# A change to a kernel

A Trainium2 kernel in raw Bass. Each change is traced through the code before it is run; then its result is given, and at the end why.

## The inputs

The reference program's inputs, by name, type and shape:

~~~text
x: float32 [3327, 128]
adj: float32 [3327, 3327]
L0_gnn_W: float32 [128, 128]
L0_gnn_b: float32 [128]
L1_gnn_cmt_weight: float32 [4096, 1]
L1_gnn_W: float32 [128, 128]
L1_gnn_a1: float32 [128, 1]
L1_gnn_a2: float32 [128, 1]
L2_gnn_node_weight: float32 [256, 128]
L2_gnn_node_bias: float32 [128]
L2_gnn_edge_weight: float32 [128, 128]
L2_gnn_edge_bias: float32 [128]
L3_gnn_gat_W: float32 [3, 128, 128]
L3_gnn_gat_a: float32 [3, 256, 1]
L3_gnn_edge_Wih: float32 [384, 128]
L3_gnn_edge_Whh: float32 [384, 128]
L3_gnn_edge_bih: float32 [384]
L3_gnn_edge_bhh: float32 [384]
L3_gnn_node_Wih: float32 [384, 128]
L3_gnn_node_Whh: float32 [384, 128]
L3_gnn_node_bih: float32 [384]
L3_gnn_node_bhh: float32 [384]
~~~

## The kernel

This version passes the check below. Parts that the changes do not touch are left out, as marked.

~~~python
from contextlib import ExitStack
import concourse.bass as bass
from concourse import mybir
from concourse.alu_op_type import AluOpType as ALU
ACT = mybir.ActivationFunctionType
AX = mybir.AxisListType
F32, BF16, F16, F8, I8, I32 = (mybir.dt.float32, mybir.dt.bfloat16, mybir.dt.float16, mybir.dt.float8e4,
                               mybir.dt.int8, mybir.dt.int32)
N, F = 3327, 128
P = 128
TILES = -(-N // P)
NP = TILES * P
GROUPS = TILES // 2
GW = 2 * P
CHUNKS = GROUPS
CW = 2 * GW
TURNED = 6
PLAIN = TILES - TURNED
# ... lines 19 to 25 stand in the diff
FAR = -1e30
MAX_WIDTH = 512
# ... lines 28 to 34 stand in the diff
WINDOWS = 14
HW_ = HEADS * WINDOWS
ROUND64 = 1.5 * 2.0 ** 23
SPAN = 40.0
def program(nc, d, out):
    ctx = ExitStack()
    with ctx:
        def sb(name, shape, dt=F32):
            return ctx.enter_context(nc.sbuf_tensor(name, shape, dt))
        def sem(name):
            return ctx.enter_context(nc.semaphore(name))
        x = sb("x", [P, TILES, F])
        y = sb("y", [P, TILES, F])
        xT = sb("xT", [P, NP])
        es = sb("es", [P, TILES, F])
        es_flat = es[:].rearrange("p t f -> p (t f)")
        shared = sb("shared", [P, NP])
        ring = sb("ring", [P, CHUNKS, CW])
        ring_flat = ring[:].rearrange("p c w -> p (c w)")
        arena = sb("arena", [P, TILES * NP // 4])
        def piece(space, at, width):
            return space[:, at:at + width]
        pos8 = arena[:].bitcast(F8).rearrange("p (t n) -> p t n", t=TILES)
        E = [piece(arena, k * NP, NP) for k in range(3)]
        rows = [piece(arena, 3 * NP, NP), piece(ring_flat, 0, NP), piece(ring_flat, NP, NP)]
        half_ = lambda space, k: space[:, k * NP // 2:(k + 1) * NP // 2].bitcast(BF16)
# ... lines 61 to 67 stand in the diff
        mbc_general = [piece(arena, k * NP, NP) for k in (3, 4)]
        turned_general = piece(arena, 5 * NP, NP)
# ... lines 70 to 72 left out
        WH_END = TILES * P // 2
        oh = piece(shared, WH_END, TILES * HW_ // 2).bitcast(BF16).rearrange("p (q c) -> p q c", c=WINDOWS)
# ... lines 75 to 90 stand in the diff
        gscr, g6 = (piece(bench, k * 6 * TILES, 6 * TILES).rearrange("p (t r) -> p t r", r=6) for k in range(2))
        hb = sb("hb", [P, 2, F])
        ident = sb("ident", [P, P])
        nid = sb("nid", [P, P])
        ones = sb("ones", [P, P])
        selE4 = sb("selE4", [P, 4, 2 * HEADS])
        selE = sb("selE", [P, 2 * HEADS])
        lone = sb("lone", [P, 1])
        others = sb("others", [P, 1])
        W1x = sb("W1x", [P, F + 1])
        W0 = sb("W0", [P, F])
        W1 = sb("W1", [P, F])
        ub_flat = ub[:].rearrange("p a n -> p (a n)")
        W1T = piece(ub_flat, 0, F)
        gWT = piece(ub_flat, F, HEADS * F).rearrange("p (k f) -> p k f", k=HEADS)
# ... lines 106 to 113 stand in the diff
        epsc = sb("epsc", [P, 1])
        padded = hb[:, 1, 0:64]
# ... lines 116 to 118 left out
        gru = sb("gru", [P, 4, G3])
        gb = sb("gb", [P, 2, 4, F])
# ... lines 121 to 125 left out
        rs, sd, D, dg, mn, fin, less_gap, rz = (cols[:, k, :] for k in range(8))
# ... lines 127 to 132 left out
        fm = few[:, 10:12]
        fr = sb("fr", [2, 4])
        row = sb("row", [1, 4])
        flag = sb("flag", [1, 4], I32)
# ... lines 137 to 150 left out
        ps = ctx.enter_context(nc.psum_tensor("ps", [P, 8, MAX_WIDTH], F32))
# ... lines 152 to 156 left out
        def Z0(par):
            return ps[:, (7, 0)[par], 0:GW].rearrange("p (a f) -> p a f", a=2)
        def GT(par):
            return ps[:, 4 + 2 * par:6 + 2 * par, :]
        V_kept = nc.dram_tensor("V_kept", [P, NP], F32, kind="Internal").ap()
# ... lines 162 to 191 stand in the diff
        root = sem("root")
        sd_done = sem("sd_done")
        D_done = sem("D_done")
        xs_done = sem("xs_done")
# ... lines 196 to 207 left out
        scored = sem("scored")
        scores_out = sem("scores_out")
# ... lines 210 to 217 stand in the diff
        exp1_part = sem("exp1_part")
        q1_part = sem("q1_part")
# ... lines 220 to 309 left out
        late_spaces = [one_space, LateCell(shared[:, NP // 2:NP // 2 + 8 * F], one_space),
                       LateCell(es_flat[:, 16 * F:24 * F], one_space)]
# ... lines 312 to 346 stand in the diff
        RP_ACT, FIRST = 5, 4
        PARTS = [(0, FIRST * MAX_WIDTH), (FIRST * MAX_WIDTH, NP)]
# ... lines 349 to 370 left out
        def either(eng, section, which, ready=None):
# ... lines 372 to 380 left out
        def ge(eng, s, value):
            if not isinstance(value, int) or value > 0:
                eng.wait_ge(s, value)
# ... lines 384 to 399 left out
        def _(sp):
            early = [(dst, d[name]) for dst, name in ((W0[:], "W0"), (W1[:], "W1"), (W1T, "W1T"), (a1, "a12"))]
# ... lines 402 to 404 left out
            for e in range(2):
                late += [(gb[:, e, 1:4].rearrange("p a f -> p (a f)"), d["gbi"][e:e + 1].to_broadcast([P, G3])),
# ... lines 407 to 445 stand in the diff
                sp.dma_start(dst, src).then_inc(late_in, 16)
            def layer2(general):
                if general:
                    for t in range(TILES):
# ... lines 450 to 454 left out
                        sp.dma_start(EL[0], d["adj"][t // 2, :, t % 2]).then_inc(gl_in, 16)
# ... lines 456 to 528 left out
        def _(pool):
# ... lines 530 to 594 left out
            def heads(general):
                if general:
                    return
                for n in range(HEADS * TILES):
                    t = n % TILES
                    pool.wait_ge(row_in[n % 3], (n // 3 + 1) * 16)
                    cut = row_at(n)[:, t * P:(t + 1) * P]
                    g_.tensor_tensor(cut, cut, nid[:], ALU.mult).then_inc(row_cut, 1)
            either(pool, heads, 2)
            for g in range(GROUPS):
                w = three_spaces[g % 3]
                pool.wait_ge(n_done, GROUPS + g + 1)
                g_.tensor_tensor(w.hm, x[:, 2 * g:2 * g + 2], w.n, ALU.subtract).then_inc(hm_done, 1)
        @block.scalar
        def _(act):
            A_ = nc.scalar.activation
            def copy_u(g):
                act.wait_ge(last_block, g // 2 + 1)
                ge(act, z_done, 2 + g - 1)
                A_(ub[:, g % 2, 0:GW], ps_flat[:, g * GW:(g + 1) * GW], ACT.Copy).then_inc(u_out, 1)
# ... lines 615 to 619 left out
            def roots(n, lo, hi):
                act.wait_ge(mv_done, n + 1)
                A_(std[:, lo:hi], var[:, lo:hi], ACT.Sqrt, bias=epsc[:], scale=1 / F).then_inc(root, 1)
            def turn_copy(n, b, bank, sums=None):
                o_, w = BLOCKS[b]
                act.wait_ge(turned, n + 1)
                if sums is None:
                    A_(xT[:, o_:o_ + w], ps[:, bank, 0:w], ACT.Copy).then_inc(xT_done, 1)
                    return
                real = min(w, N - o_)
                op = A_(xT[:, o_:o_ + real], ps[:, bank, 0:real], ACT.Copy, accum_out=sums[:, b:b + 1])
# ... lines 631 to 658 stand in the diff
                    dot(g - 3)
# ... lines 660 to 663 left out
            def row_scores(b):
                o_, w = BLOCKS[b]
                act.wait_ge(f1_done, b + 1)
                A_(rp[:, o_:o_ + w], ps[:, b, 0:w], ACT.Relu, bias=spans[:, 0:1]).then_inc(rp_done, 1)
            for b in range(NB):
                turn_copy(b, b, TURN1[b], xs7)
                if b == 2:
                    act.wait_ge(small, GAP_READY)
# ... lines 672 to 677 left out
            def layer2(general):
                if general:
                    for b, (o_, w) in enumerate(BLOCKS):
                        act.wait_ge(gl_mm, b + 1)
                        A_(shared[:, o_:o_ + w], ps[:, b, 0:w], ACT.Copy).then_inc(gl_bc, 1)
# ... lines 683 to 844 left out
            def node():
# ... lines 846 to 852 left out
                for g in range(GROUPS):
                    act.wait_ge(u7_done, g + 1)
                    ge(act, g3_done, GROUPS + g - 1)
                    A_(ub[:, g % 2, 0:GW], NU(g % 2), ACT.Copy, scale=1.0 / HEADS).then_inc(u7_out, 1)
# ... lines 857 to 864 left out
                act.wait_ge(small, OUT_READY)
                for t in range(OUT_VE, TILES):
                    A_(x[:, t], y[:, t], ACT.Identity, scale=rstd[:, t:t + 1], bias=diff[:, t:t + 1]).then_inc(x_rest, 1)
# ... lines 868 to 872 left out
        def _(pe):
            mm = nc.tensor.matmul
            pe.sem_inc(z_done, 2)
            pe.wait_ge(consts, CONSTS)
# ... lines 877 to 886 stand in the diff
                for tt in range(2):
                    last = mm(Z(par)[:, tt], lhsT=ub[:, par, tt * P:(tt + 1) * P], rhs=w, start=True, stop=True)
                last.then_inc(z_done, 1)
            def turn(first, before, banks):
                for b, (o_, w) in enumerate(BLOCKS):
                    pe.wait_ge(x_done, first + (o_ + w) // P)
                    if b >= len(banks):
                        pe.wait_ge(xT_done, before + b + 1 - len(banks))
# ... lines 895 to 949 stand in the diff
            keep_busy(3, xT[:, 0:MAX_WIDTH], 5)
            def spread_f1(b):
                o_, w = BLOCKS[b]
                pe.wait_ge(xT_done, b + 1)
                mm(ps[:, b, 0:w], lhsT=w12[:, 0:1].to_broadcast([P, P]), rhs=xT[:, o_:o_ + w], start=True, stop=True).then_inc(f1_done, 1)
            for b, (o_, w) in enumerate(BLOCKS):
# ... lines 956 to 958 left out
                for q in range(w // P):
                    last = nc.tensor.transpose(ps[:, TURN1[b], q * P:(q + 1) * P], x[:, o_ // P + q], ident[:])
# ... lines 961 to 970 stand in the diff
            def layer2(general):
                if general:
                    pe.wait_ge(gl_pre, 1)
                    mm(ps[:, 7, 0:P], lhsT=ones[:], rhs=hb[:, 0], start=True, stop=True).then_inc(gl_row, 1)
# ... lines 975 to 1028 left out
            def heads_vectors():
                pe.wait_ge(late_in, W_LATE)
# ... lines 1031 to 1037 stand in the diff
                        pe.wait_ge(u2_out, b + 1)
                        if negative:
                            pe.wait_ge(un_out, b + 1)
                        if b == 0:
                            pe.wait_ge(z_out, 2 + 2 * GROUPS)
                            pe.wait_ge(small, V6_READY)
                        ge(pe, z2_out, b - 1)
                        parts = [(ub, 0), (upb, 1)] + ([(unb, 2)] if negative else [])
                        for tt, t in enumerate(tiles_of(b)):
                            for k, (u, w) in enumerate(parts):
                                last = mm(ps[:, 6 + b % 2, tt * P:(tt + 1) * P], lhsT=u[:, b % 2, tt * P:(tt + 1) * P],
                                          rhs=W2[:, w], start=(k == 0), stop=(k == len(parts) - 1))
                        last.then_inc(z2_done, 1)
                    for n, b, t, o_, w in chunks():
# ... lines 1052 to 1063 left out
                        first, final = t == 0, t == TILES - 1
# ... lines 1065 to 1255 left out
                def node():
                    def node_gates(g):
# ... lines 1258 to 1264 left out
                        for tt in range(2):
# ... lines 1266 to 1269 left out
                            last = mm(gt[:, F:4 * F], lhsT=ut, rhs=gru[:, 2], start=False, stop=True)
                        last.then_inc(g3_done, 1)
                    for g in range(GROUPS):
# ... lines 1273 to 1275 left out
                        for tt in range(2):
                            last = nc.tensor.transpose(NU(g % 2)[:, tt * P:(tt + 1) * P], es[:, g * 2 + tt], ident[:])
# ... lines 1278 to 1297 left out
        def _(ve):
            v = nc.vector
            steps = [0]
            def step(ins):
                ins.then_inc(small, 1)
                steps[0] += 1
                ve.wait_ge(small, steps[0])
            ve.sem_inc(z_out, 2)
            step(v.memset(epsc[:], EPS))
# ... lines 1307 to 1313 stand in the diff
                step(v.tensor_tensor(W1x[:, 0:F], W1[:], ps[:, 7, P:2 * P], ALU.subtract))
# ... lines 1315 to 1321 stand in the diff
                step(v.tensor_tensor(gru[:, 3], gru[:, 3], ps[:, 6, P:P + G3], ALU.subtract))
                check(steps[0], V6_READY)
# ... lines 1324 to 1328 left out
                step(v.tensor_scalar(state_weights[:, G3:], state_weights[:, G3:], lone[:], None, ALU.mult))
                step(v.tensor_scalar(others[:], lone[:], -1.0, 1.0, ALU.mult, ALU.add))
# ... lines 1331 to 1337 stand in the diff
                step(v.tensor_scalar(w2_sum, w2_sum, -1.0, None, ALU.mult))
            def tile(a, t):
                return a[:, bass.ds(t, 1)].rearrange("p o f -> p (o f)")
            def column(a, t):
# ... lines 1342 to 1412 stand in the diff
                    op = v.bn_stats(stats[:, 2 * g + tt], y[:, 2 * g + tt])
# ... lines 1414 to 1434 left out
            def split_x(c):
                cut = slice(2 * c, 2 * c + 2)
                ve.wait_ge(x_done, TILES + 2 * c + 2)
                v.tensor_copy(x16[:, cut, 0], x[:, cut]).then_inc(x16_done, 1)
                ve.wait_ge(x16_done, 2 * c + 1)
                v.tensor_tensor(x16[:, cut, 1], x[:, cut], x16[:, cut, 0], ALU.subtract).then_inc(x16_done, 1)
            def column_scores(t):
# ... lines 1442 to 1448 left out
                    step(v.tensor_scalar(nf2, f2, -1.0, None, ALU.mult))
                if t == 5:
# ... lines 1451 to 1463 stand in the diff
                    v.tensor_scalar(flag[0:1, 1:2], row[0:1, 2:3], SPAN, None, ALU.is_le)
                    v.scalar_tensor_tensor(flag[0:1, BOTH:BOTH + 1], row[0:1, 2:3], SPAN, flag[0:1, 0:1], ALU.is_le,
                                           ALU.min).then_inc(flag_ready, 1)
# ... lines 1467 to 1955 left out
                node()
            either(ve, heads_and_node, 2)
# ... lines 1958 to 1963 stand in the diff
FR_READY = 21
# ... lines 1965 to 1980 left out
def kernel(**inputs):
# ... lines 1982 to 1987 left out
    adj = np.pad(get("adj"), ((0, pad), (0, pad)))
    adjT = adj.T
# ... lines 1990 to 1992 left out
    arrays = {
# ... lines 1994 to 1999 stand in the diff
        "W1": get("L1_gnn_W"),
# ... lines 2001 to 2019 left out
~~~

## The check

Each version is built for the chip and then run in the instruction-level simulator with its race detector on. The run must end, and the outputs must be finite and agree with the reference within bounds. A version can fail by a data race, a semaphore race, a deadlock, NaN or inf, wrong values, a read of memory that it has not written, or a refusal by the build. The simulator fills memory that was never written with NaN and refuses most reads of bytes that still belong to an earlier tile.

## Change 1, to the kernel above

~~~diff
--- before.py
+++ after.py
@@ -19,7 +19,9 @@
 SC = TURNED * P
 MC = NP - SC
 PITCH = NP // 4
-NAT_STEPS = 24
+STRIP_TILES = TURNED
+TAIL = 3
+LAST_STEPS = TILES - TAIL
 HEADS = 3
 ALPHA = 0.2
 EPS = 1e-5
@@ -28,7 +30,6 @@
 BLOCKS = [(o, min(MAX_WIDTH, NP - o)) for o in range(0, NP, MAX_WIDTH)]
 NB = len(BLOCKS)
 BT = MAX_WIDTH // P
-HALF = 3 * MAX_WIDTH
 G3 = 3 * F
 VR = 6 * HEADS
 WIN = 128.0
@@ -61,7 +62,9 @@
         tops = [half_(shared, 0), half_(arena, 8), half_(arena, 9)]
         below = [half_(arena, 10 + k) for k in range(3)]
         UT = shared
-        nat = [shared[:], es_flat, xT[:], y[:].rearrange("p t f -> p (t f)")]
+        nat = [shared[:], xT[:]]
+        y_flat = y[:].rearrange("p t f -> p (t f)")
+        S = piece(y_flat, 0, MC)
         turned_tile = [piece(ring_flat, 0, NP), piece(ring_flat, NP, NP)]
         EL = [es_flat, turned_tile[1], turned_tile[0], shared[:]]
         rp = xT
@@ -75,16 +78,16 @@
         WS = WH_END + TILES * HW_ // 2
         T3, tw, dl, a0 = (piece(shared, WS + k * BT * HW_, BT * HW_) for k in range(4))
         ub = sb("ub", [P, 2, MAX_WIDTH])
-        thrown = sb("thrown", [P, NP])
+        spare = sb("spare", [P, MC + MC // 2])
+        trash = piece(spare, MC, MC // 2).bitcast(BF16)
         upb = piece(es_flat, 0, 2 * MAX_WIDTH).rearrange("p (a n) -> p a n", a=2)
         unb = piece(es_flat, 16 * F, 2 * MAX_WIDTH).rearrange("p (a n) -> p a n", a=2)
         binned = unb
         bench = sb("bench", [P, 4 * GW])
         stage = piece(bench, 2 * GW, 2 * GW).rearrange("p (a n) -> p a n", a=2)
-        w2_diag = piece(bench, 2 * GW, P)
-        scaled = piece(bench, 0, 4 * P).rearrange("p (a n) -> p a n", a=4)
+        scaled = piece(bench, 0, 8 * P).rearrange("p (a n) -> p a n", a=8)
         hb4 = piece(bench, 0, BT * F).rearrange("p (a f) -> p a f", a=BT)
-        summed0 = piece(bench, 2 * GW, BT * F).rearrange("p (a f) -> p a f", a=BT)
+        summed0 = piece(bench, GW, BT * F).rearrange("p (a f) -> p a f", a=BT)
         nm16 = piece(bench, 2 * GW, 2 * GW).bitcast(F16).rearrange("p (a n) -> p a n", a=2)[:, :, 0:MAX_WIDTH]
         Q78 = TILES * HEADS
         raw, e_, dd, idx, ctr, tt_, r1, r2, v_ = (piece(bench, k * Q78, Q78) for k in range(9))
@@ -106,8 +109,10 @@
         a1 = piece(ub_flat, 4 * F, 2)
         ga = piece(ub_flat, 4 * F + 2, 2 * HEADS).rearrange("p (k a) -> p k a", a=2)
         b2_two = piece(ub_flat, 5 * F, 2 * F).rearrange("p (k f) -> p k f", k=2)
+        quarters = piece(ub_flat, 5 * F, 2 * F).rearrange("p (k f) -> p k f", k=2)
+        w2_diag = piece(ub_flat, 7 * F, F)
         w2_row = hb[:, 1]
-        yw = piece(ring_flat, 0, NP).rearrange("p (t f) -> p t f", t=TILES)
+        yw = shared[:].rearrange("p (t f) -> p t f", t=TILES)
         w12 = sb("w12", [P, 2])
         W2 = sb("W2", [P, 3, F])
         gW = sb("gW", [P, HEADS, F])
@@ -162,30 +167,27 @@
         points_kept = nc.dram_tensor("points_kept", [HEADS, NP], BF16, kind="Internal").ap()
         weights_in = sem("weights_in")
         x_in = sem("x_in")
-        w2_spread = sem("w2_spread")
+        side_product = sem("side_product")
         yw_done = sem("yw_done")
         dot_done = sem("dot_done")
         gl_pre = sem("gl_pre")
         gl_row = sem("gl_row")
         late_in = sem("late_in")
         consts = sem("consts")
-        wprod = sem("wprod")
-        late_prod = sem("late_prod")
-        nat_in = [sem(f"nat_in{k}") for k in range(4)]
-        nat_used = sem("nat_used")
+        strips_in = [sem(f"strips_in{n}") for n in range(STRIP_TILES)]
+        nat_in = [sem("nat_in0"), sem("nat_in1")]
         pos_done = sem("pos_done")
-        tile_in = [sem("tile_in0"), sem("tile_in1")]
+        added = sem("added")
+        tile_in = [sem(f"tile_in{k}") for k in range(4)]
         tile_used = sem("tile_used")
-        rows_turned = sem("rows_turned")
-        last_half = sem("last_half")
-        strip_act = sem("strip_act")
-        strip_ve = sem("strip_ve")
+        kept_used = sem("kept_used")
+        quarter_out = sem("quarter_out")
+        row_total = sem("row_total")
         last_block = sem("last_block")
         summed = sem("summed")
         checked = sem("checked")
         diag_done = sem("diag_done")
         small = sem("small")
-        flag_row = sem("flag_row")
         flag_ready = sem("flag_ready")
         ring_in = [sem(f"ring_in{c}") for c in range(CHUNKS)]
         ring_free = sem("ring_free")
@@ -210,8 +212,6 @@
         picked = sem("picked")
         picked_out = sem("picked_out")
         f1_done = sem("f1_done")
-        span_turned = sem("span_turned")
-        span_spread = sem("span_spread")
         rp_done = sem("rp_done")
         rp_rest = sem("rp_rest")
         low1_part = sem("low1_part")
@@ -312,35 +312,37 @@
         LATE_AT = [3, 9, 15]
         three_spaces = [Cells(ring_flat[:, 16 * F * n:16 * F * (n + 1)]) for n in range(3)]
         state_weights = gb[:, 1].rearrange("p a f -> p (a f)")
-        WEIGHTS_A_TILE, WEIGHTS_PE, WEIGHTS_VE = 4, 8, 9
+        WEIGHTS_A_TILE, WEIGHTS_AT, W2_AT = 4, 8, 12
+        W1_PRODUCTS, W2_SPREAD, FLAG_ROW, SPAN_TURNED, SPAN_SPREAD, LATE_PRODUCTS = range(1, 7)
         OUT_VE, OUT_MID = 14, 20
         CONSTS = 6 + 2 * WINDOWS
         W_EARLY, W_LATE = 16 * 5, 16 * 13
         gru_flat = gru[:].rearrange("p a f -> p (a f)")
         arena_rows = arena[:].rearrange("p (t w) -> p t w", t=TILES)
+        gb_flat = gb[:].rearrange("p e a f -> p (e a f)")
+        aside_strips = {0: piece(gru_flat, 0, SC), 22: piece(gru_flat, SC, SC), 1: piece(gb_flat, 0, SC), 2: piece(y_flat, MC, SC)}
         def strip(t):
-            return piece(gru_flat, 0, SC) if t == 0 else piece(arena, (t - 1) * PITCH, SC)
-        CUTS = [list(range(t, min(t + 4, TILES))) for t in range(1, TILES, 4)]
-        CUTS[-1].append(0)
-        CUT_ACT, CUT_VE = (0,), (1, 2, 3, 4, 5, 6)
+            if t in aside_strips:
+                return aside_strips[t]
+            return piece(spare, (t - 23) * SC, SC) if t > 22 else piece(arena, (t - 1) * PITCH, SC)
         below_zero = less_gap
-        def cut_bank(n, q):
-            return (n * len(CUTS) + q) % 8
-        def cut_copied(eng, c):
-            n, q = divmod(c, len(CUTS))
-            if q in CUT_ACT:
-                eng.wait_ge(strip_act, n * len(CUT_ACT) + CUT_ACT.index(q) + 1)
-            else:
-                eng.wait_ge(strip_ve, n * len(CUT_VE) + CUT_VE.index(q) + 1)
-        def strip_parts(n, q):
-            at = (TURNED - 1 - n) * P
-            full = [t for t in CUTS[q] if t]
-            source = ps[:, cut_bank(n, q), :].rearrange("p (a f) -> p a f", f=P)
-            yield arena_rows[:, full[0] - 1:full[-1], at:at + P], source[:, 0:len(full)]
-            if len(full) < len(CUTS[q]):
-                yield strip(0)[:, at:at + P], source[:, len(full)]
-        def scanned_until(s):
-            return min(TILES, TURNED + max(0, (s + 1) * PLAIN // NAT_STEPS))
+        tile_space = [piece(ring_flat, 0, MC), piece(ring_flat, NP, MC), piece(es_flat, 0, MC), piece(spare, 0, MC)]
+        SLOT = [(0, 1, 2)[s % 3] if s < 8 else (3, 2, 0, 1)[s % 4] for s in range(TILES)]
+        SLOT_BEFORE = [max((j for j in range(s) if SLOT[j] == SLOT[s]), default=None) for s in range(TILES)]
+        def tile_count(s):
+            return 16 * SLOT[:s + 1].count(SLOT[s])
+        def nat_width(t):
+            return min(t + 3, TILES) * P
+        def added_width(t):
+            return min(t - 2, PLAIN) * P
+        def total_count(n):
+            return 2 * n + 2 if n < STRIP_TILES else STRIP_TILES + n + 1
+        def tile_checked(s):
+            return s + 1 if s < STRIP_TILES else 2 * s + 1
+        def strip_checked(s):
+            return STRIP_TILES + s + 1 if s < STRIP_TILES else 2 * s + 2
+        def columns_added(t):
+            return TILES - (t + 3)
         R2 = 0
         R3 = R2 + NB * TILES
         RELU_TILES = list(range(2, TILES, 3))
@@ -407,39 +409,53 @@
                          (stage[:, e], d["gbh"][e:e + 1, F:].to_broadcast([P, 2 * F])),
                          (gb[:, e, 0], d["gbh"][e:e + 1, 0:F].to_broadcast([P, F]))]
             assert 16 * len(early) == W_EARLY and 16 * len(late) == W_LATE
+            def strip_load(n):
+                at = (TURNED - 1 - n) * P
+                src = d["adjC"][n]
+                ends = gru_flat[:, 0:2 * SC].rearrange("p (a w) -> p a w", a=2)
+                two = src.rearrange("p (a b) f -> p a b f", a=2)
+                for dst, src_ in ((arena_rows[:, 2:21, at:at + P], src[:, 3:22]),
+                                  (spare[:, 0:3 * SC].rearrange("p (a w) -> p a w", a=3)[:, :, at:at + P], src[:, 23:26]),
+                                  (ends[:, 0, at:at + P], src[:, 0]), (ends[:, 1, at:at + P], src[:, 22]),
+                                  (strip(1)[:, at:at + P], src[:, 1]), (strip(2)[:, at:at + P], src[:, 2])):
+                    sp.dma_start(dst, src_).then_inc(strips_in[n], 16)
             def nat_load(n):
-                if n >= 4:
-                    sp.wait_ge(nat_used, n - 3)
-                    sp.wait_ge(rows_turned, min(n - 3, TURNED) * len(CUTS))
-                    if n - 4 >= TURNED:
-                        sp.wait_ge(checked, n - 3 - TURNED)
-                    else:
-                        sp.wait_ge(summed, n - 3)
                 t = TILES - 1 - n
-                sp.dma_start(nat[n % 4], d["adj"][t // 2, :, t % 2]).then_inc(nat_in[n % 4], 16)
+                if n == STRIP_TILES + 1:
+                    sp.wait_ge(x_in, 32)
+                if n >= STRIP_TILES + 2:
+                    sp.wait_ge(diag_done, 2 * (n - 2) + 1)
+                sp.dma_start(nat[n % 2][:, 0:nat_width(t)], d["adj"][t // 2, :, t % 2, 0:nat_width(t)]).then_inc(nat_in[n % 2], 16)
             def tile_load(s):
-                cut = HALF if s == TILES - 1 else MC
-                sp.dma_start(turned_tile[s % 2][:, 0:cut], d["adjR"][TILES - 1 - s, :, 0:cut]).then_inc(tile_in[s % 2], 16)
-                if cut < MC:
-                    sp.dma_start(turned_tile[s % 2][:, cut:MC], d["adjR"][TILES - 1 - s, :, cut:MC]).then_inc(last_half, 16)
+                before = SLOT_BEFORE[s]
+                if s == 8:
+                    sp.wait_ge(kept_used, STRIP_TILES - 1)
+                    sp.wait_ge(checked, strip_checked(STRIP_TILES - 1))
+                    sp.wait_ge(pos_done, STRIP_TILES + 1)
+                if before is not None:
+                    sp.wait_ge(tile_used, before + 1)
+                    sp.wait_ge(checked, tile_checked(before))
+                    sp.wait_ge(pos_done, before + 1)
+                    sp.wait_ge(added, before + 1)
+                sp.dma_start(tile_space[SLOT[s]], d["adjR"][TILES - 1 - s, :, 0:MC]).then_inc(tile_in[SLOT[s]], 16)
             sp.sem_inc(ring_free, CHUNKS)
-            for n in range(4):
-                nat_load(n)
-            nat_load(4)
-            nat_load(5)
-            sp.dma_start(x[:], d["x"]).then_inc(x_in, 16)
+            strip_load(0)
+            sp.dma_start(x[:, PLAIN:], d["x"][:, PLAIN:]).then_inc(x_in, 16)
+            strip_load(1)
             tile_load(0)
+            strip_load(2)
             tile_load(1)
-            loaded = TURNED
-            for s in range(TILES):
-                if s >= 2:
-                    sp.wait_ge(tile_used, s - 1)
-                    sp.wait_ge(pos_done, s - 1)
-                    tile_load(s)
-                while loaded < min(TILES, scanned_until(s - 2) + (2, 2, 3)[s] if s < 3 else scanned_until(s - 2) + 4):
-                    nat_load(loaded)
-                    loaded += 1
-                for dst, src in early[WEIGHTS_A_TILE * (s - 2):WEIGHTS_A_TILE * (s - 1)] if s >= 2 else []:
+            strip_load(3)
+            tile_load(2)
+            strip_load(4)
+            strip_load(5)
+            tile_load(3)
+            sp.dma_start(x[:, 0:PLAIN], d["x"][:, 0:PLAIN]).then_inc(x_in, 16)
+            for s in range(4, TILES):
+                if s + 2 < TILES:
+                    nat_load(s + 2)
+                tile_load(s)
+                for dst, src in early[WEIGHTS_A_TILE * (s - 5):WEIGHTS_A_TILE * (s - 4)] if s >= 5 else []:
                     sp.dma_start(dst, src).then_inc(weights_in, 16)
             sp.wait_ge(y_done, GROUPS)
             for dst, src in late:
@@ -631,28 +647,56 @@
                 if real < w:
                     op = A_(xT[:, o_ + real:o_ + w], ps[:, bank, real:w], ACT.Copy)
                 op.then_inc(xT_done, 1)
+            def quarter_copy(n):
+                act.wait_ge(row_total, 2 * n + 1)
+                A_(quarters[:, n % 2], ps[:, 7, n % 2 * P:(n % 2 + 1) * P], ACT.Copy).then_inc(quarter_out, 1)
+            def row_root(n):
+                t = TILES - 1 - n
+                act.wait_ge(row_total, total_count(n))
+                total = ps[:, 7, 2 * P + 2 * t:2 * P + 2 * t + 1]
+                if n < STRIP_TILES:
+                    A_(sd[:, t:t + 1], total, ACT.Sqrt, bias=ones[:, 0:1], scale=1 / 32).then_inc(sd_done, 1)
+                else:
+                    act.wait_ge(summed, n - STRIP_TILES + 1)
+                    A_(sd[:, t:t + 1], total, ACT.Sqrt, bias=rs[:, t:t + 1]).then_inc(sd_done, 1)
             def row_sums(n):
                 t = TILES - 1 - n
-                act.wait_ge(nat_in[n % 4], (n // 4 + 1) * 16)
-                if n == 0:
-                    act.wait_ge(consts, 1)
-                if n > TURNED:
-                    act.wait_ge(checked, n - TURNED)
-                A_(thrown[:], nat[n % 4], ACT.Copy, accum_out=rs[:, t:t + 1]).then_inc(summed, 1)
-                act.wait_ge(summed, n + 1)
-                A_(sd[:, t:t + 1], rs[:, t:t + 1], ACT.Sqrt, bias=ones[:, 0:1]).then_inc(sd_done, 1)
-                if n >= TURNED:
-                    A_(thrown[:], nat[n % 4], ACT.Relu, scale=-1.0, accum_out=below_zero[:, t:t + 1]).then_inc(checked, 1)
-            def strip_copies(n):
-                for q in CUT_ACT:
-                    act.wait_ge(rows_turned, n * len(CUTS) + q + 1)
-                    for dst, src in strip_parts(n, q):
-                        op = A_(dst, src, ACT.Copy)
-                    op.then_inc(strip_act, 1)
-            for n in range(TILES):
-                row_sums(n)
-                if n < TURNED:
-                    strip_copies(n)
+                act.wait_ge(nat_in[n % 2], (n - STRIP_TILES) // 2 * 16 + 16)
+                part = nat[n % 2][:, 0:nat_width(t)]
+                A_(part, part, ACT.Copy, accum_out=rs[:, t:t + 1]).then_inc(summed, 1)
+            def tile_check(s):
+                t = TILES - 1 - s
+                act.wait_ge(tile_in[SLOT[s]], tile_count(s))
+                ge(act, checked, tile_checked(s) - 1)
+                A_(trash, tile_space[SLOT[s]], ACT.Relu, scale=-1.0, accum_out=below_zero[:, t:t + 1]).then_inc(checked, 1)
+            def strip_check(s):
+                t = TILES - 1 - s
+                act.wait_ge(checked, strip_checked(s) - 1)
+                A_(trash[:, 0:SC], strip(t), ACT.Relu, scale=-1.0, accum_out=mn[:, t:t + 1]).then_inc(checked, 1)
+            act.wait_ge(consts, 1)
+            quarter_copy(0)
+            row_root(0)
+            quarter_copy(1)
+            row_root(1)
+            tile_check(0)
+            for s in range(1, STRIP_TILES - 1):
+                quarter_copy(s + 1)
+                row_root(s + 1)
+                if s == STRIP_TILES - 2:
+                    row_sums(s + 2)
+                    row_root(s + 2)
+                tile_check(s)
+            for s in range(STRIP_TILES - 1, TILES):
+                if s + 2 < TILES:
+                    row_sums(s + 2)
+                    row_root(s + 2)
+                tile_check(s)
+                if s == STRIP_TILES - 1:
+                    for n in range(STRIP_TILES):
+                        act.wait_ge(strips_in[n], 96)
+                        strip_check(n)
+                else:
+                    strip_check(s)
             for g in range(GROUPS):
                 copy_u(g)
                 if g >= 3:
@@ -877,10 +921,10 @@
             def weight_products():
                 pe.wait_ge(weights_in, W_EARLY)
                 mm(ps[:, 7, 0:2], lhsT=W1T, rhs=a1, start=True, stop=True)
-                mm(ps[:, 7, P:2 * P], lhsT=lone[:].to_broadcast([P, P]), rhs=W1[:], start=True, stop=True).then_inc(wprod, 1)
+                mm(ps[:, 7, P:2 * P], lhsT=lone[:].to_broadcast([P, P]), rhs=W1[:], start=True, stop=True).then_inc(side_product, 1)
             def spread_w2():
                 pe.wait_ge(small, DIAG_READY)
-                mm(ps[:, 7, 3 * P:4 * P], lhsT=ones[:], rhs=w2_diag, start=True, stop=True).then_inc(w2_spread, 1)
+                mm(ps[:, 7, 3 * P:4 * P], lhsT=ones[:], rhs=w2_diag, start=True, stop=True).then_inc(side_product, 1)
             def product(seq, g, par, w, Z):
                 pe.wait_ge(u_out, seq * GROUPS + g + 1)
                 pe.wait_ge(z_out, seq * GROUPS + g + (2 if is_(g, 0) else 1))
@@ -895,55 +939,88 @@
                     for q in range(w // P):
                         last = nc.tensor.transpose(ps[:, banks[b % len(banks)], q * P:(q + 1) * P], x[:, o_ // P + q], ident[:])
                     last.then_inc(turned, 1)
-            def turn_rows(n):
-                pe.wait_ge(nat_in[n % 4], (n // 4 + 1) * 16)
-                for q, tiles in enumerate(CUTS):
-                    c = n * len(CUTS) + q
-                    if c >= 8:
-                        cut_copied(pe, c - 8)
-                    for k, t in enumerate(tiles):
-                        last = nc.tensor.transpose(ps[:, cut_bank(n, q), k * P:(k + 1) * P], nat[n % 4][:, t * P:(t + 1) * P], ident[:])
-                    last.then_inc(rows_turned, 1)
-            for n in range(TURNED):
-                turn_rows(n)
-            pe.wait_ge(strip_act, TURNED * len(CUT_ACT))
-            pe.wait_ge(strip_ve, TURNED * len(CUT_VE))
-            for s in range(TILES):
+            def quarter_sums(n):
+                at = (TURNED - 1 - n) * P
+                pe.wait_ge(strips_in[n], 96)
+                ge(pe, sd_done, n)
+                for q in range(TILES):
+                    part = 32 * (q % 4)
+                    last = mm(ps[part:part + 32, 7, n % 2 * P:(n % 2 + 1) * P], lhsT=ones[:, 0:32], rhs=strip(q)[:, at:at + P],
+                              start=(q < 4), stop=(q >= TILES - 4))
+                last.then_inc(row_total, 1)
+            def total(n):
+                t = TILES - 1 - n
+                ge(pe, sd_done, n)
+                if n == WEIGHTS_AT + 2:
+                    pe.wait_ge(small, W1_READY)
+                if n == W2_AT + 2:
+                    pe.wait_ge(small, W2_READY)
+                if n < STRIP_TILES:
+                    pe.wait_ge(quarter_out, n + 1)
+                    rows_ = quarters[:, n % 2]
+                else:
+                    pe.wait_ge(added, columns_added(t))
+                    rows_ = S[:, t * P:(t + 1) * P]
+                mm(ps[:, 7, 2 * P + 2 * t:2 * P + 2 * t + 2], lhsT=rows_, rhs=ones[:, 0:2], start=True, stop=True).then_inc(row_total, 1)
+            def column(s, b, start=False, stop=False):
                 t = TILES - 1 - s
-                first, final = s == 0, s == TILES - 1
-                if s == WEIGHTS_PE:
+                o_, w = BLOCKS[b]
+                at = t % BT * P
+                def itself():
+                    mm(ps[:, b, at:at + P], lhsT=scaled[:, s % 8], rhs=ident[:], start=False, stop=False)
+                if not start and t // BT == b:
+                    itself()
+                moving = strip(t)[:, o_ - MC:o_ - MC + w] if o_ >= MC else tile_space[SLOT[s]][:, o_:o_ + w]
+                op = mm(ps[:, b, 0:w], lhsT=scaled[:, s % 8], rhs=moving, start=start, stop=stop)
+                if start and t // BT == b:
+                    itself()
+                return op
+            quarter_sums(0)
+            total(0)
+            quarter_sums(1)
+            for s in range(LAST_STEPS):
+                if s < STRIP_TILES - 1 and s:
+                    quarter_sums(s + 1)
+                if s == WEIGHTS_AT:
+                    pe.wait_ge(sd_done, s + 2)
                     weight_products()
-                if s == WEIGHTS_VE + 3:
+                if s == W2_AT:
+                    pe.wait_ge(sd_done, s + 2)
                     spread_w2()
+                if s == STRIP_TILES - 1:
+                    for k in range(STRIP_TILES - 1):
+                        column(k, 5, start=(k == 0)).then_inc(kept_used, 1)
                 pe.wait_ge(xs_done, s + 1)
-                if final:
+                for k, b in enumerate((6, 0, 1, 2, 3, 4) if s < STRIP_TILES - 1 else (5, 6, 0, 1, 2, 3, 4)):
+                    if b == 0:
+                        pe.wait_ge(tile_in[SLOT[s]], tile_count(s))
+                    op = column(s, b, start=(s == 0))
+                    if b == 4:
+                        op.then_inc(tile_used, 1)
+                    if k == 2:
+                        if s < STRIP_TILES - 1:
+                            total(s + 1)
+                        if s >= STRIP_TILES - 2:
+                            total(s + 2)
+                    if k == 5 and s == LAST_STEPS - 1:
+                        total(s + 3)
+            for b in range(NB):
+                for s in range(LAST_STEPS, TILES):
+                    if b == 0:
+                        pe.wait_ge(xs_done, s + 1)
+                        pe.wait_ge(tile_in[SLOT[s]], tile_count(s))
+                    op = column(s, b, stop=(s == TILES - 1))
+                op.then_inc(last_block, 1)
+                if b == 0:
                     pe.wait_ge(small, MIN_READY)
-                    mm(ps[0:1, 7, 2 * P:3 * P], lhsT=fin[:, 0:1], rhs=ident[:], start=True, stop=True).then_inc(flag_row, 1)
-                for b in (0, 1, 2, 3, 4, 5, 6) if final else (5, 6, 0, 1, 2, 3, 4):
-                    o_, w = BLOCKS[b]
-                    at = t % BT * P
-                    def itself():
-                        mm(ps[:, b, at:at + P], lhsT=scaled[:, s % 4], rhs=ident[:], start=False, stop=False)
-                    if b == 0:
-                        pe.wait_ge(tile_in[s % 2], (s // 2 + 1) * 16)
-                    if final and o_ == HALF:
-                        pe.wait_ge(last_half, 16)
-                    if not first and t // BT == b:
-                        itself()
-                    moving = strip(t)[:, o_ - MC:o_ - MC + w] if o_ >= MC else turned_tile[s % 2][:, o_:o_ + w]
-                    op = mm(ps[:, b, 0:w], lhsT=scaled[:, s % 4], rhs=moving, start=first, stop=final)
-                    if final:
-                        op.then_inc(last_block, 1)
-                    elif b == 4:
-                        op.then_inc(tile_used, 1)
-                    if first and t // BT == b:
-                        itself()
-                    if final and b:
-                        if b == 1:
-                            pe.wait_ge(flag_ready, 1)
-                        product(0, b - 1, (b - 1) % 2, W0[:], Z0)
-            for g in range(NB - 1, GROUPS):
-                product(0, g, g % 2, W0[:], Z0)
+                    pe.wait_ge(sd_done, TILES)
+                    mm(ps[0:1, 7, 2 * P:3 * P], lhsT=fin[:, 0:1], rhs=ident[:], start=True, stop=True).then_inc(side_product, 1)
+                if b == 1:
+                    pe.wait_ge(flag_ready, 1)
+                if b:
+                    for g in (2 * b - 2, 2 * b - 1):
+                        product(0, g, g % 2, W0[:], Z0)
+            product(0, GROUPS - 1, (GROUPS - 1) % 2, W0[:], Z0)
             def keep_busy(bank, rhs, times):
                 for _ in range(times):
                     mm(ps[:, bank, :], lhsT=ident[:], rhs=rhs, start=True, stop=True)
@@ -961,10 +1038,10 @@
                 last.then_inc(turned, 1)
                 if b == 1:
                     pe.wait_ge(small, FM_READY)
-                    nc.tensor.transpose(ps[0:2, 7, P:2 * P], fm, ident[:]).then_inc(span_turned, 1)
+                    nc.tensor.transpose(ps[0:2, 7, P:2 * P], fm, ident[:]).then_inc(side_product, 1)
                 if b == 2:
                     pe.wait_ge(small, FR_READY)
-                    mm(ps[:, 7, 2 * P:2 * P + 2], lhsT=ones[0:2, :], rhs=fr[:, 2:4], start=True, stop=True).then_inc(span_spread, 1)
+                    mm(ps[:, 7, 2 * P:2 * P + 2], lhsT=ones[0:2, :], rhs=fr[:, 2:4], start=True, stop=True).then_inc(side_product, 1)
                 if b:
                     spread_f1(b - 1)
             spread_f1(NB - 1)
@@ -1031,7 +1108,7 @@
                 pe.wait_ge(z_out, 2 + 2 * GROUPS)
                 for k in range(HEADS):
                     mm(ps[:, 6, 2 * k:2 * k + 2], lhsT=gWT[:, k], rhs=ga[:, k], start=True, stop=True)
-                mm(ps[:, 6, P:P + G3], lhsT=lone[:].to_broadcast([P, P]), rhs=gru[:, 3], start=True, stop=True).then_inc(late_prod, 1)
+                mm(ps[:, 6, P:P + G3], lhsT=lone[:].to_broadcast([P, P]), rhs=gru[:, 3], start=True, stop=True).then_inc(side_product, 1)
             def after_layer2(negative):
                 def layer3(negative):
                     def product3(b):
@@ -1307,7 +1384,7 @@
             ve.wait_ge(consts, CONSTS)
             def weight_steps():
                 ve.wait_ge(weights_in, W_EARLY)
-                ve.wait_ge(wprod, 1)
+                ve.wait_ge(side_product, W1_PRODUCTS)
                 step(v.tensor_copy(w12[:], ps[:, 7, 0:2]))
                 step(v.tensor_scalar(w2_diag, ident[:], w12[:, 1:2], None, ALU.mult))
                 check(steps[0], DIAG_READY)
@@ -1315,7 +1392,7 @@
                 step(v.tensor_copy(W1x[:, F:F + 1], lone[:]))
                 step(v.tensor_reduce(selE[:], selE4[:].rearrange("p a q -> p q a"), AX.X, ALU.add))
             def late_steps():
-                ve.wait_ge(late_prod, 1)
+                ve.wait_ge(side_product, LATE_PRODUCTS)
                 step(v.memset(padded, 0.0))
                 v.tensor_copy(some[:, 0:HEADS], selE[:, 0:HEADS])
                 step(v.tensor_copy(v6[:, 0:2 * HEADS].rearrange("p (a k) -> p a k", a=2), ps[:, 6, 0:2 * HEADS].rearrange("p (k a) -> p a k", a=2)))
@@ -1331,7 +1408,7 @@
                 step(v.tensor_copy(ident16, ident[:]))
                 check(steps[0], LATE_READY)
             def w2_steps():
-                ve.wait_ge(w2_spread, 1)
+                ve.wait_ge(side_product, W2_SPREAD)
                 step(v.tensor_copy(w2_row, ps[:, 7, 3 * P:4 * P]))
                 check(steps[0], W2_READY)
                 step(v.tensor_reduce(w2_sum, w2_row, AX.X, ALU.add))
@@ -1342,71 +1419,85 @@
                 return a[:, bass.ds(t, 1)]
             def column2(a, g):
                 return a[:, bass.ds(g * 2, 2)]
-            def scale(s):
-                t = TILES - 1 - s
-                ve.wait_ge(sd_done, s + 1)
+            def scale(n):
+                t = TILES - 1 - n
+                if n == 0:
+                    ve.wait_ge(x_in, 16)
+                if n == STRIP_TILES:
+                    ve.wait_ge(x_in, 32)
+                if n == 8:
+                    ve.wait_ge(kept_used, STRIP_TILES - 1)
+                ge(ve, tile_used, n - 7)
+                ve.wait_ge(sd_done, n + 1)
                 v.reciprocal(D[:, t:t + 1], sd[:, t:t + 1]).then_inc(D_done, 1)
-                ve.wait_ge(D_done, s + 1)
-                if s >= 4:
-                    ve.wait_ge(tile_used, s - 3)
-                v.tensor_scalar(scaled[:, s % 4], x[:, t], D[:, t:t + 1], None, ALU.mult).then_inc(xs_done, 1)
+                ve.wait_ge(D_done, n + 1)
+                v.tensor_scalar(scaled[:, n % 8], x[:, t], D[:, t:t + 1], None, ALU.mult).then_inc(xs_done, 1)
             def scan(n):
                 t = TILES - 1 - n
-                ve.wait_ge(nat_in[n % 4], (n // 4 + 1) * 16)
-                ge(ve, diag_done, n)
-                v.tensor_tensor(hb[:, 0], nat[n % 4][:, t * P:(t + 1) * P], ident[:], ALU.mult).then_inc(nat_used, 1)
-                ve.wait_ge(nat_used, n + 1)
+                if n < STRIP_TILES:
+                    ve.wait_ge(strips_in[n], 96)
+                    own = strip(t)[:, t * P - MC:(t + 1) * P - MC]
+                else:
+                    ve.wait_ge(summed, n - STRIP_TILES + 1)
+                    own = nat[n % 2][:, t * P:(t + 1) * P]
+                ge(ve, diag_done, 2 * n)
+                v.tensor_tensor(hb[:, 0], own, ident[:], ALU.mult).then_inc(diag_done, 1)
+                ve.wait_ge(diag_done, 2 * n + 1)
                 v.tensor_reduce(dg[:, t:t + 1], hb[:, 0], AX.X, ALU.add).then_inc(diag_done, 1)
-            def strip_copies(n):
-                for q in CUT_VE:
-                    ve.wait_ge(rows_turned, n * len(CUTS) + q + 1)
-                    for dst, src in strip_parts(n, q):
-                        op = v.tensor_copy(dst, src)
-                    op.then_inc(strip_ve, 1)
-            def pattern(s):
+            def tile_pattern(s):
                 t = TILES - 1 - s
-                ge(ve, tile_used, s)
-                if s == TILES - 1:
-                    ve.wait_ge(flag_row, 1)
-                    step(v.tensor_reduce(row[0:1, 0:1], ps[0:1, 7, 2 * P:3 * P], AX.X, ALU.min))
-                    v.tensor_scalar(flag[0:1, 0:1], row[0:1, 0:1], 0.0, None, ALU.is_ge).then_inc(flag_ready, 1)
+                if s >= STRIP_TILES - 1:
+                    ge(ve, tile_used, min(s, LAST_STEPS))
+                    ve.wait_ge(kept_used, STRIP_TILES - 1)
+                    ve.wait_ge(checked, strip_checked(max(s, STRIP_TILES) - 1))
+                ve.wait_ge(tile_in[SLOT[s]], tile_count(s))
+                v.tensor_scalar(pos8[:, t, 0:MC], tile_space[SLOT[s]], 0.0, None, ALU.is_gt, saturate=False).then_inc(pos_done, 1)
+            def strip_pattern(s):
+                t = TILES - 1 - s
+                v.tensor_scalar(pos8[:, t, MC:], strip(t), 0.0, None, ALU.is_gt, saturate=False)
+            def add_column(s):
+                t = TILES - 1 - s
+                if t < 3:
+                    ve.sem_inc(added, 1)
+                    return
+                w = added_width(t)
+                ge(ve, added, s)
                 if s == 0:
-                    ve.wait_ge(strip_act, TURNED * len(CUT_ACT))
-                    ve.wait_ge(strip_ve, TURNED * len(CUT_VE))
-                for q in ([t] if s == 0 else []) + ([t - 1] if t else []):
-                    v.tensor_reduce(mn[:, q:q + 1], strip(q), AX.X, ALU.min)
-                v.tensor_scalar(pos8[:, t, MC:], strip(t), 0.0, None, ALU.is_gt, saturate=False)
-                ve.wait_ge(tile_in[s % 2], (s // 2 + 1) * 16)
-                cut = HALF if s == TILES - 1 else MC
-                op = v.tensor_scalar(pos8[:, t, 0:cut], turned_tile[s % 2][:, 0:cut], 0.0, None, ALU.is_gt, saturate=False)
-                if cut < MC:
-                    ve.wait_ge(last_half, 16)
-                    op = v.tensor_scalar(pos8[:, t, cut:MC], turned_tile[s % 2][:, cut:MC], 0.0, None, ALU.is_gt, saturate=False)
-                op.then_inc(pos_done, 1)
-            for n in range(TURNED):
-                scan(n)
-                strip_copies(n)
-            ve.wait_ge(x_in, 16)
-            for s in range(4):
-                scale(s)
+                    v.tensor_scalar(S, tile_space[SLOT[s]], lone[:], None, ALU.add).then_inc(added, 1)
+                else:
+                    v.tensor_tensor(S[:, 0:w], S[:, 0:w], tile_space[SLOT[s]][:, 0:w], ALU.add).then_inc(added, 1)
+            scale(0)
             for s in range(TILES):
-                if 4 <= s + 1 < TILES:
+                if s == STRIP_TILES - 1:
+                    for n in range(STRIP_TILES):
+                        strip_pattern(n)
+                if s >= STRIP_TILES:
+                    strip_pattern(s)
+                tile_pattern(s)
+                if s < STRIP_TILES - 1:
                     scale(s + 1)
-                for n in range(scanned_until(s - 1), scanned_until(s)):
-                    scan(n)
-                pattern(s)
-                if s == WEIGHTS_VE:
+                add_column(s)
+                if s < STRIP_TILES:
+                    scan(s)
+                if s == WEIGHTS_AT:
                     weight_steps()
-                if s == WEIGHTS_VE + 4:
+                if s == W2_AT:
                     w2_steps()
-                if s == TILES - 2:
-                    ve.wait_ge(diag_done, TILES)
-                    ve.wait_ge(checked, PLAIN)
-                    ve.wait_ge(pos_done, TILES - 1)
-                    v.tensor_reduce(fin[:, 0:1], mn[:, :], AX.X, ALU.min)
-                    step(v.tensor_reduce(fin[:, 1:2], below_zero[:, 0:PLAIN], AX.X, ALU.max))
-                    step(v.scalar_tensor_tensor(fin[:, 0:1], fin[:, 1:2], -1.0, fin[:, 0:1], ALU.mult, ALU.min))
-                    check(steps[0], MIN_READY)
+                if STRIP_TILES - 2 <= s < TILES - 2:
+                    scan(s + 2)
+                    if s < LAST_STEPS:
+                        scale(s + 2)
+                    if s == LAST_STEPS - 1:
+                        scale(s + 3)
+            ve.wait_ge(diag_done, 2 * TILES)
+            ve.wait_ge(checked, strip_checked(TILES - 1))
+            v.tensor_reduce(fin[:, 0:1], mn[:, :], AX.X, ALU.max)
+            step(v.tensor_reduce(fin[:, 1:2], below_zero[:, :], AX.X, ALU.max))
+            step(v.scalar_tensor_tensor(fin[:, 0:1], fin[:, 1:2], -1.0, fin[:, 0:1], ALU.mult, ALU.subtract))
+            check(steps[0], MIN_READY)
+            ve.wait_ge(side_product, FLAG_ROW)
+            step(v.tensor_reduce(row[0:1, 0:1], ps[0:1, 7, 2 * P:3 * P], AX.X, ALU.min))
+            v.tensor_scalar(flag[0:1, 0:1], row[0:1, 0:1], 0.0, None, ALU.is_ge).then_inc(flag_ready, 1)
             def statistics0(g):
                 ve.wait_ge(y_done, g + 1)
                 for tt in range(2):
@@ -1451,13 +1542,13 @@
                     step(v.tensor_reduce(fm[:, 1:2], nf2, AX.X, ALU.max))
                     check(steps[0], FM_READY)
                 if t == 9:
-                    ve.wait_ge(span_turned, 1)
+                    ve.wait_ge(side_product, SPAN_TURNED)
                     step(v.tensor_reduce(fr[:, 0:1], ps[0:2, 7, P:2 * P], AX.X, ALU.max))
                 if t == 10:
                     step(v.tensor_scalar(fr[:, 2:4], ident[0:2, 0:2], fr[:, 0:1], None, ALU.mult))
                     check(steps[0], FR_READY)
                 if t == 15:
-                    ve.wait_ge(span_spread, 1)
+                    ve.wait_ge(side_product, SPAN_SPREAD)
                     step(v.tensor_copy(spans, ps[:, 7, 2 * P:2 * P + 2]))
                 if t == 16:
                     step(v.tensor_tensor(row[0:1, 2:3], spans[0:1, 0:1], spans[0:1, 1:2], ALU.add))
@@ -1958,6 +2049,7 @@
 def check(got, want):
     assert got == want, (got, want)
 DIAG_READY = 3
+W1_READY = 4
 W2_READY = 7
 MIN_READY = 11
 FM_READY = 19
@@ -1994,6 +2086,7 @@
         "adj": adj.reshape(GROUPS, 2, P, NP).transpose(0, 2, 1, 3),
         "adjB": wide.reshape(TILES, P, NB, MAX_WIDTH).transpose(2, 0, 1, 3),
         "adjR": adjT.reshape(TILES, P, NP),
+        "adjC": adjT.reshape(TILES, P, TILES, P)[:, :, :PLAIN - 1:-1].transpose(2, 1, 0, 3),
         "x": xin.reshape(TILES, P, F).transpose(1, 0, 2),
         "W0": get("L0_gnn_W"),
         "b0": get("L0_gnn_b")[None],
~~~

### Trace

1. Hunks in order.
 - Constants: `STRIP_TILES` 6, `TAIL` 3, `LAST_STEPS` 23. `HALF` and `NAT_STEPS` go.
 - Buffers: `nat` on `shared` and `xT`; `S` on `y`; `spare` replaces `thrown`; `scaled` has 8 slots; `summed0`, `w2_diag`, `quarters` and `yw` are placed anew.
 - Semaphores: 13 names go and 13 come; `side_product` merges six.
 - Helpers: strips lie in `arena`, `spare`, `gru`, `gb`, `y`; tiles take four spaces by `SLOT`.
 - SP: strip loads are new; natural-row and tile loads are reordered.
 - ACT: quarter copies, roots, `tile_check`, `strip_check`.
 - PE: `quarter_sums`, `total`, `column`; the last three tiles go bank by bank.
 - DVE: `strip_pattern` and `tile_pattern` are split, `add_column` is new, and the negativity minimum moves to ACT.
 - Host: `W1_READY` 4 and `adjC`.

2. Sizes: TILES 26, NP 3328, MC 2560, SC 768, PITCH 832, PLAIN 20. `SLOT` runs 0,1,2,0,1,2,0,1, then 3,2,0,1 repeating from s=8.
 `strip_load` writes `arena_rows[:, 2:21]`, which is strips 3 to 21. The `spare` view takes 23 to 25, `ends` takes 0 and 22, and the last two DMAs take 1 and 2. That makes six DMAs and 96 increments, equal to `wait_ge(strips_in[n], 96)`.

3. Is tile 8 loaded over strips 23 to 25 in `spare` too early? It waits for `kept_used` 5, `checked` 12 and `pos_done` 7. Those follow the bank-5 columns and earlier quarter sums on PE, strip checks 0 to 5 on ACT, and strip patterns 0 to 5 plus tile pattern 6 on DVE. Closed by the `if s == 8` waits.

4. Bank 7 is shared by quarter sums, totals and side products.
 - Each `quarter_sums(n)` and `total(n)` waits `sd_done` n, and ACT does the quarter copy before that root. `total(10)` waits `W1_READY`.
 - Step counts: memset 1, `w12` 2, `w2_diag` 3, `W1x` 4. The constant agrees.
 - `total(14)` waits `W2_READY`. The flag product waits `sd_done` 26, and `product(0, 0)` waits `flag_ready`. Closed.

5. Sums: `added_width(t')` = t'-2 tiles, so column tile t receives all t' ≥ t+3, and `columns_added(t)` is 23-t. Later adds are no wider than t tiles and do not touch the part `total` reads. `lone` supplies the one. The first six use 32 copies divided by 32, with bias one. The values are consistent.

6. `scaled` has eight slots. The last three tiles use 7, 0 and 1, bench words 896 to 1024 and 0 to 256. `summed0` at 256 to 768 avoids them. Strip 2 in `y` from word 2560 is last read at bank 6, before `product(0, 10)` can produce tile 20. Other uses of `summed0` and `hb4` are left out.

7. Loads: tile 3 waits only on step 0, so the second x load is reached before `scale(6)` needs `x_in` 32. `nat_load(8)` waits `diag_done` 13, which is scan 6 at DVE step 4. `nat_load(10)` waits 17, scan 8 at step 6. No cycle appears.

8. Now `pos8` against the strips. `pos8 = arena[:].bitcast(F8)` gives tile t the arena words t·832 to t·832+832. `strip(t+1)` is `piece(arena, t * PITCH, SC)`, words t·832 to t·832+768.
 `strip_pattern` writes `pos8[:, t, MC:]`, bytes 2560 to 3328, which is words 640 to 832 of that row. It therefore overwrites words 640 to 768 of `strip(t+1)`. Does every reader of `strip(t+1)` finish first?

9. For s=0 to 4, t=25 to 21, the strip above is in `spare` or `gru` or does not exist, so the early tile patterns are harmless. At DVE s=5 the loop calls `strip_pattern(0)` to `strip_pattern(5)` before `tile_pattern(5)`. With n=5, t=20, the write covers arena words 17280 to 17472. `strip(21)` is words 16640 to 17408. The overlap is words 17280 to 17408, 128 words in every partition.

10. Readers of `strip(21)`:
 - DVE's own `strip_pattern(4)` and `scan(4)` are earlier on its queue.
 - PE's `column(4, 6)` reads words 512 to 768. It comes before `total(6)`, whose `row_total` lets ACT give `sd_done` 7, and DVE's `scale(6)` at s=4 has waited for that. The Trainium skill's tensor engine page states that matmuls complete in program order, so this reader is ordered.
 - `column(4, 5)` reads words 0 to 512, outside the overlap. The quarter sums are covered by their roots.

11. The remaining reader is ACT: `strip_check(4)` does `A_(trash[:, 0:SC], strip(t), ACT.Relu, ...)` over all 768 words of `strip(21)`.
 ACT runs it in step 5, after `row_sums(7)`, `row_root(7)`, `tile_check(5)` and strip checks 0 to 3. It raises `checked` to 11.
 The latest ACT events DVE has met before `strip_pattern(5)` are `summed` 1 from `scan(6)` and `sd_done` 7 from `scale(6)`. Both precede `strip_check(4)` on ACT.
 `strip_pattern` contains no wait. The needed `ve.wait_ge(checked, strip_checked(max(s, STRIP_TILES) - 1))` is inside `tile_pattern(5)`, which comes afterwards.

12. Could another chain carry the order? By then DVE has waited on tile loads 0 to 4, `x_in`, strips and its own counters. Tile load 4 waits `checked` for tile 1 only (2), and `nat_load(6)` has no wait on checks. None reaches 11. The Trainium skill's overview says the engines run in parallel and synchronize only through semaphores, so the pair is unordered.

13. Does it recur? At s=6, `strip_pattern(6)` overwrites part of `strip(20)`. `strip_check(5)` is count 12, already waited by `tile_pattern(5)`, so that trip is safe.
 At s=7, t=18 overwrites words 640 to 768 of `strip(19)`, read by `strip_check(6)`, count 14. `tile_pattern(6)` waited only 12. `scale(8)` waits `sd_done` 9, and `row_root(8)` precedes `strip_check(6)` on ACT. Unordered again. At s=15, `strip_check(14)` gives 30 while `tile_pattern(14)` waited 28. The last trips use strips outside `arena`.

14. Weighing: an ACT read and a DVE write of the same `arena` bytes have no order, first at `strip_check(4)` against `strip_pattern(5)`. The old code took the strip minimum on DVE itself, ahead of the overwrite; moving it to ACT needs a wait that sits one call too late. The missing order holds on every schedule. No deadlock or wrong count was found, and the SBUF total cannot be formed with declarations left out. The forecast is a data race.

Verdict before the run: it fails with a data race (chance of passing: 6 in 100).

### Result

The version deadlocked.

~~~text
DeadlockException: Deadlock detected!
simulate(): machine quiescent with 21 timeline(s) still parked — deadlock:
  Core 0: DVE waits for an instruction of its own.
  The program has branches, so an instruction said to be still to come may never run.
  Core 0: DVE is stuck at I-16864 (TensorTensor, kernel.py:1444): diag_done (Sem130) is 10 and must be >= 12. DVE I-16864 (TensorTensor, kernel.py:1444) would add 1, but DVE is stuck at it; 41 more instructions would add to it.
  Core 0: PL is stuck at I-1813 (EventSemaphore, just before kernel.py:567): small (Sem131) is 1 and must be >= 7. DVE I-16946 (TensorCopy, kernel.py:1388) would add 1, but comes 51 instructions after I-16864, where DVE is stuck; 79 more instructions wo
~~~

## Trying a fix

DVE is stuck in `scan` at `diag_done` 10, wanting 12; the Pool line, cut short, wants `small` 7 from later DVE steps and only follows. Each scan adds two to `diag_done`, and `scan(n)` first waits 2n. Steps 0 to 4 call `scan(0)` to `scan(4)`, making 10. At s=4 the changed condition `STRIP_TILES - 2 <= s` also calls `scan(6)`, which waits 12, while `scan(5)` stands at s=5 on the same queue. The repair must put `scan(5)` before `scan(6)`: both counts and `nat_load`'s waits assume that order, and lowering a wait would break them. The race of steps 8 to 13 is also real: `strip_pattern` overwrites `strip(t+1)` before `tile_pattern` waits on `checked`. Those waits belong ahead of both patterns.

~~~diff
--- before.py
+++ after.py
@@ -1447,8 +1447,4 @@
             def tile_pattern(s):
                 t = TILES - 1 - s
-                if s >= STRIP_TILES - 1:
-                    ge(ve, tile_used, min(s, LAST_STEPS))
-                    ve.wait_ge(kept_used, STRIP_TILES - 1)
-                    ve.wait_ge(checked, strip_checked(max(s, STRIP_TILES) - 1))
                 ve.wait_ge(tile_in[SLOT[s]], tile_count(s))
                 v.tensor_scalar(pos8[:, t, 0:MC], tile_space[SLOT[s]], 0.0, None, ALU.is_gt, saturate=False).then_inc(pos_done, 1)
@@ -1469,4 +1465,8 @@
             scale(0)
             for s in range(TILES):
+                if s >= STRIP_TILES - 1:
+                    ge(ve, tile_used, min(s, LAST_STEPS))
+                    ve.wait_ge(kept_used, STRIP_TILES - 1)
+                    ve.wait_ge(checked, strip_checked(max(s, STRIP_TILES) - 1))
                 if s == STRIP_TILES - 1:
                     for n in range(STRIP_TILES):
@@ -1478,6 +1478,8 @@
                     scale(s + 1)
                 add_column(s)
-                if s < STRIP_TILES:
+                if s < STRIP_TILES - 1:
                     scan(s)
+                if s == STRIP_TILES - 2:
+                    scan(s + 1)
                 if s == WEIGHTS_AT:
                     weight_steps()
~~~

Scans now run 0 to 25 in order, so `diag_done` is 2n before each and 52 at the end. `scan(5)` needs `strips_in[5]`, whose loads wait on nothing. The moved waits pass no signal that `strip_pattern` gives, so they add no cycle, and they cover `strip_check(s-1)` before its strip is overwritten. The deadlock came early; the reuse of `ring`, `es`, `shared` and `bench` in left-out lines may still hide a fault. That is the main risk. Chance of passing: 77 in 100.

The patched version failed with a data race.

~~~text
RaceCondition: Single-core race (core 0)
WRITE(arena) without proper synchronization with prior op READ(arena) which is DVE instruction #44, but this WRITE is only synchronized with DVE instructions through #38.
Prior Instruction I-16884 : DVE TensorScalarPtr out=[dt.float8e4@arena_set+72448:[[86528, 128], [1, 768]]] in=[dt.float32@arena_set+16640:[[21632, 128], [1, 768]], 0] op0=AluOpType.is_gt reverse0=False op1=AluOpType.bypass reverse1=False apply_transpose=False is_tensor_scalar_addr=False is_scalar_tensor_tensor=False is_tensor_tensor_scan=False negate_second_output=False 
[cut]
~~~

### A second try, on top of the first

Change 1's deadlock is gone, and a same-engine race that it hid shows. The named read is `strip_pattern(4)`: input word 16640 is `strip(21)`, and output element 72448 is 21·3328+2560. The write's own line is cut, but next on DVE comes `strip_pattern(5)`, which writes words 17280 to 17472, overlapping the read. The counts fit: #38 is likely the reciprocal of `scale(6)`, #39 its product, and #40 to #44 patterns 0 to 4, with no wait on a later DVE result. Queue order alone does not satisfy the detector. Change 1 made these calls adjacent. Patterns 0 to 4 write no live strip, so they can run after `scan(5)`; the `diag_done` wait of `scan(6)` then covers them with every count kept. Later strip patterns already have scan and scale waits between them.

~~~diff
--- before.py
+++ after.py
@@ -1469,8 +1469,4 @@
                     ve.wait_ge(kept_used, STRIP_TILES - 1)
                     ve.wait_ge(checked, strip_checked(max(s, STRIP_TILES) - 1))
-                if s == STRIP_TILES - 1:
-                    for n in range(STRIP_TILES):
-                        strip_pattern(n)
-                if s >= STRIP_TILES:
                     strip_pattern(s)
                 tile_pattern(s)
@@ -1482,4 +1478,6 @@
                 if s == STRIP_TILES - 2:
                     scan(s + 1)
+                    for n in range(STRIP_TILES - 1):
+                        strip_pattern(n)
                 if s == WEIGHTS_AT:
                     weight_steps()
~~~

By `scan(6)` DVE has waited for all of `strips_in`, so patterns 0 to 4 read loaded data, and they write rows 21 to 25 above every strip in `arena`. `scan(6)` waits `diag_done` 13, counted by an operation after them, before `strip_pattern(5)` overwrites `strip(21)`. No count changes and no wait is added, so a new cycle is unlikely. The remaining risk is another race or a wrong value in the reused spaces of left-out lines, which no run has reached yet. Chance of passing: 76 in 100.

The patched version passed the check.

The pass confirms the scan order and both arena orders together; no run tested the `checked` move alone, and a chip was not used. It cures the fault. Patterns 0 to 4 now hold back `scan(6)` and `scale(6)`, and from s=5 strip patterns wait for `checked`. "Later strip patterns already have scan and scale waits between them" fails at the end: none stands between patterns 24 and 25, harmlessly, since strips 0 to 2 lie outside `arena`.

## Why change 1 failed

A wait in an in-order stream cannot be met by a later instruction of that stream. The Trainium skill's tensor engine page gives VectorE a strict FIFO, and its hang guide lists unsatisfiable semaphore waits among the causes, so a chip would hang too (not run). Before the change the scans ran in one rising sequence: six in a loop of their own, then those that `scanned_until` added at each step.

The second fault has another rule. The detector does not take a place on the DVE queue as order between a DVE read and a later DVE overwrite: a wait or an explicit drain has to stand in between, and the wait has to cover the reading instruction or a later DVE compute instruction, directly or through another engine. Five strip patterns raised nothing and were followed at once by the overwriting one. The second patch puts a scan, which raises `diag_done` and is waited for, in between. Whether a chip would corrupt this particular pair was not tested.

The trace in hindsight. Step 7 went wrong. It noted "`nat_load(8)` waits `diag_done` 13, which is scan 6 at DVE step 4" and closed with "No cycle appears", without asking what `scan(6)` itself waits for. Listing the calls at s = 4 and 5 gives 4, 6, 5, 7, against `ge(ve, diag_done, 2 * n)`. Step 11 then took `scan(6)` as passed, and step 14 found no deadlock.

The race of steps 8 to 13 is a real missing order by the printed waits, but the failing version stops at s = 4 and never reaches `strip_pattern(5)`. The patched version waits for `checked` before it, and no run tested that order alone.

Step 10 called `strip_pattern(4)` ordered because it is "earlier on its queue". The first try's run refused just that pair. `scan(4)`, in the same sentence, is covered by later waits. Step 3 holds: `pos_done` 7 comes from a tile pattern behind the strip patterns.

Step 1's "13 names go and 13 come" is a miscount: eleven semaphore names go and six come, besides the resized `nat_in` and `tile_in`.

To carry over. When a change calls a routine whose wait counts its own earlier calls from two places in a loop, write out the call order at the trips where both places are active and compare each wait with the count reached. Where DVE overwrites bytes that an earlier DVE instruction has read, this detector asks for order in between: a wait on the reading instruction, on a later DVE compute instruction or on another engine's instruction that itself waited for one of these, or an explicit drain; queue order alone does not satisfy it.
